# A change to a kernel

A Trainium2 kernel in raw Bass. Each change is traced through the code before it is run; then its result is given, and at the end why.

## The inputs

The reference program's inputs, by name, type and shape:

~~~text
x: float32 [2, 1024, 256]
ctx_768: float32 [2, 77, 192]
L0_attn_W_in: float32 [2064, 256]
L0_attn_b_in: float32 [2064]
L0_attn_in_ln_w: float32 [256]
L0_attn_in_ln_b: float32 [256]
L0_attn_W_out: float32 [256, 512]
L0_attn_out_ln_w: float32 [256]
L0_attn_out_ln_b: float32 [256]
L0_attn_smear_factor: float32 [16]
L0_attn_log_scale: float32 [16]
L0_xattn_Wq: float32 [256, 1024]
L0_xattn_Wk: float32 [192, 1024]
L0_xattn_Wv: float32 [192, 1024]
L0_xattn_Wout: float32 [1024, 256]
L0_xattn_bout: float32 [256]
L0_ffn_gate_w: bfloat16 [32, 256]
L0_ffn_bias: float32 [32]
L0_ffn_W1: bfloat16 [32, 256, 128]
L0_ffn_W3: bfloat16 [32, 256, 128]
L0_ffn_W2: bfloat16 [32, 128, 256]
L0_ffn_sw1: bfloat16 [128, 256]
L0_ffn_sw3: bfloat16 [128, 256]
L0_ffn_sw2: bfloat16 [256, 128]
L1_attn_Wq: float32 [256, 1024]
L1_attn_Wk: float32 [256, 256]
L1_attn_Wv: float32 [256, 256]
L1_attn_Wo: float32 [1024, 256]
L1_xattn_Wq: float32 [256, 256]
L1_xattn_bq: float32 [256]
L1_xattn_Wkv: float32 [512, 192]
L1_xattn_bkv: float32 [512]
L1_xattn_Wo: float32 [256, 256]
L1_xattn_bo: float32 [256]
L1_ffn_Ws1: float32 [256, 128]
L1_ffn_Ws2: float32 [128, 256]
L1_ffn_W1: float32 [8, 256, 128]
L1_ffn_W2: float32 [8, 128, 256]
L1_ffn_Wr: float32 [256, 8]
L2_attn_Wq: float32 [256, 256]
L2_attn_Wk: float32 [256, 256]
L2_attn_Wv: float32 [256, 256]
L2_attn_Wo: float32 [256, 256]
L2_xattn_Wq: float32 [256, 256]
L2_xattn_Wk: float32 [256, 192]
L2_xattn_Wv: float32 [256, 192]
L2_xattn_Wo: float32 [256, 256]
L2_xattn_bo: float32 [256]
L2_ffn_prototypes: float32 [32, 256]
L2_ffn_B: float32 [32, 16, 256]
L2_ffn_A: float32 [32, 256, 16]
L2_ffn_bias: float32 [32, 256]
L2_ffn_temp: float32 []
L3_attn_W_dq: float32 [128, 256]
L3_attn_W_uq: float32 [256, 128]
L3_attn_W_dkv: float32 [128, 256]
L3_attn_W_uk: float32 [256, 128]
L3_attn_W_uv: float32 [256, 128]
L3_attn_W_o: float32 [256, 256]
L3_xattn_g_x: float32 [256]
L3_xattn_b_x: float32 [256]
L3_xattn_g_c: float32 [192]
L3_xattn_b_c: float32 [192]
L3_xattn_Wq: float32 [256, 1024]
L3_xattn_Wk: float32 [192, 1024]
L3_xattn_Wv: float32 [192, 1024]
L3_xattn_Wo: float32 [1024, 256]
L3_ffn_ln_scale: float32 [256]
L3_ffn_ln_bias: float32 [256]
L3_ffn_attn_w: float32 [256, 256]
L3_ffn_attn_b: float32 [256]
L3_ffn_gate_w: float32 [8, 256]
L3_ffn_w1: float32 [8, 256, 1024]
L3_ffn_b1: float32 [8, 1024]
L3_ffn_w2: float32 [8, 1024, 256]
L3_ffn_b2: float32 [8, 256]
L3_ffn_next_w: float32 [256, 256]
L3_ffn_next_b: float32 [256]
~~~

## The kernel

This version passes the check below. Parts that the changes do not touch are left out, as marked.

~~~python
from contextlib import ExitStack, contextmanager
import concourse.bass as bass
from concourse import mybir
F32 = mybir.dt.float32
BF16 = mybir.dt.bfloat16
ALU = mybir.AluOpType
ACT = mybir.ActivationFunctionType
AX = mybir.AxisListType
P = 128
D = 256
DC = D // P
B, T = 2, 1024
N = B * T
NT = N // P
TB = T // P
M = 77
CTX = 192
# ... lines 18 to 33 left out
    def __init__(self, eng, sem, n, turn):
        self.eng, self.sem, self.n, self.turn, self.at = eng, sem, n, turn, 0
# ... lines 36 to 39 left out
    def value(self, at=None):
        return self.turn * self.n + (self.at if at is None else at)
    def wait(self, at=None):
# ... lines 43 to 45 left out
class Phase:
    def __init__(self, k, name):
        self.k, self.name, self.ctx, self.sems, self.s = k, name, ExitStack(), [], {}
    def sb(self, name, shape, dt=F32):
        return self.ctx.enter_context(self.k.nc.sbuf_tensor(f"{self.name}_{name}", shape, dt))
    def sem(self, name):
        s = self.k.nc.alloc_semaphore(f"{self.name}_{name}")
        self.sems.append(s)
        return s
    def sems_of(self, names):
        self.s.update({n: self.sem(n) for n in names.split()})
# ... lines 57 to 66 left out
    def __init__(self, ph, x_in, x_out, xt_out, bias=None, pre=None):
        self.ph, self.x_in, self.x_out, self.xt_out, self.bias, self.pre = ph, x_in, x_out, xt_out, bias, pre
        k = ph.k
        self.y = k.ps[:, 2:4, :].rearrange("p b (t d) -> p (b t) d", d=D)
        self.y_of = lambda g: self.y
        self.own_y = True
        self.by_head = None
        self.tp = k.ps[:, 4:6, :]
        self.xin = ph.sb("xin", [P, GT, D])
        self.r = ph.sb("r", [P, GT, D])
        self.stats = ph.sb("stats", [P, GT, 6])
        self.mv = ph.sb("mv", [P, GT, 2])
        self.ve = ph.sb("ve", [P, GT])
        self.gap = ph.sb("gap", [P, 1])
        self.sd = ph.sb("sd", [P, GT])
        self.rs = ph.sb("rs", [P, GT])
        self.xn = ph.sb("xn", [P, GT, D])
        self.xts = ph.sb("xts", [P, DC, GN])
        ph.sems_of("y_ready xin_ld r_done chain ve_ready sd_ready xn_ready xn_turned xts_ready x_st xt_st")
        self.norms = 2 if pre else 1
        self.n_chain = (self.norms - 1) * (3 * GT + 3) + (bias is not None) + 2 * GT + 1
    def load(self, sp, g):
        ph = self.ph
        after(sp, ph.s["r_done"], g)
        sp.dma_start(self.xin[:], self.x_in[ds(g * GN, GN), :].rearrange("(t p) d -> p t d", p=P)).then_inc(ph.s["xin_ld"], 16)
    def store(self, pool, g):
        ph = self.ph
# ... lines 94 to 102 left out
    def _norm(self, dve, ch, g, n, src, dst, done=None):
        ph = self.ph
# ... lines 105 to 125 left out
        ph = self.ph
# ... lines 127 to 153 left out
        ph = self.ph
# ... lines 155 to 162 left out
        ph = self.ph
# ... lines 164 to 253 left out
    def __init__(self, tiles, scores, mask_at, maxima, exps, turns, values, group, first, last):
        self.tiles, self.scores, self.mask_at, self.maxima, self.exps = tiles, scores, mask_at, maxima, exps
        self.turns, self.values, self.group, self.first, self.last = turns, values, group, first, last
def causal_units(dh):
    per = min(TB, 512 // dh)
    units = []
# ... lines 260 to 270 left out
    units = []
# ... lines 272 to 275 left out
        scores = [(j * step, n_blocks * M, t, kb[0] * M) for j, t in enumerate(tiles)]
        turns = [[(j * step + n * M, M, n * 512 + j * P) for j in range(GT)] for n in range(n_blocks)]
        values = [[(n * 512 + j * P, kb[n]) for n in range(n_blocks)] for j in range(GT)]
        exps = [(j, j * step, j * step + n_blocks * M) for j in range(GT)]
# ... lines 280 to 283 left out
def attention(k, name, units, heads, dk, dh, qt, kt, v_all, o_all, kv_of=1, n_keys=N, key_rows=P):
    nc = k.nc
    cross = units[0].mask_at is None
    HB = min(2, heads)
    turns = heads // HB
    U = len(units)
# ... lines 290 to 293 left out
    before = [sum(len(u.turns) for u in units[:i]) for i in range(U + 1)]
    G = before[-1]
    OG = units[-1].group + 1
    per = units[0].per
    with Phase(k, name) as ph:
        nslot = HB if small else 1
        qs = ph.sb("q", [kd, nslot, kc, N])
        ks = ph.sb("k", [kd, nslot, kc, n_keys])
        vs = ph.sb("v", [key_rows, HB, nblk, dh]) if small else None
        probs = ph.sb("probs", [P, 2, 1024])
        pt = ph.sb("pt", [P, 2, 1024])
        nmax = ph.sb("nmax", [P, 2, GT])
        sums = ph.sb("sums", [P, 2, per])
# ... lines 307 to 310 left out
        S = [k.ps[:, 0:2, :].rearrange("p b c -> p (b c)"), k.ps[:, 2:4, :].rearrange("p b c -> p (b c)")]
        TP = [k.ps[:, 4, :], k.ps[:, 5, :]]
        O = [k.ps[:, 6, :], k.ps[:, 7, :]]
        steps = [(p, u) for p in range(HB) for u in range(U)]
        W = HB * U
        def groups_before(n):
            return (n // U) * G + before[n % U]
        with nc.Block() as block:
# ... lines 319 to 340 left out
                        pool.sem_inc(ph.s["passed"], 1)
                        pool.tensor_copy(vs[:, p, :, :], v_all[0:key_rows, :, ds(kh * dh, dh)]).then_inc(v_ready[p], 1)
            @block.tensor
            def _(pe):
                pe.sem_inc(ph.s["values"], W)
                with times(pe, turns) as t:
                    base = t * W
                    def scores(n):
                        p, i = steps[n]
                        u = units[i]
                        if i == 0:
                            pe.wait_ge(q_ld[p], 16 * t + 16)
                            pe.wait_ge(k_ld[p], 16 * t + 16)
                        pe.wait_ge(ph.s["exps"], base + n + 1)
                        s = S[n % 2]
                        for c0, w, tile, key in u.scores:
                            own = u.mask_at is not None and c0 <= u.mask_at < c0 + w
                            for c in range(kc):
                                ins = pe.matmul(s[:, c0:c0 + w], qs[:, p, c, tile * P:(tile + 1) * P], ks[:, p, c, key:key + w],
                                                start=c == 0, stop=c == kc - 1 and not own)
                            if own:
                                ins = pe.matmul(s[:, u.mask_at:u.mask_at + P], k.ident_b[:], k.mask[:], start=False, stop=True)
                        ins.then_inc(ph.s["scores"], 1)
                    def turn(n):
# ... lines 365 to 368 left out
                        for a, group in enumerate(u.turns):
                            pe.wait_ge(ph.s["moved"], t * (HB * G) + g0 + a + 1)
                            for src, rows, dst in group:
                                at = dst % 512
                                ins = pe.transpose(TP[(g0 + a) % 2][0:rows, at:at + P], probs[:, n % 2, src:src + rows], k.ident[:])
                            ins.then_inc(ph.s["turned"], 1)
                    def values(n):
                        p, i = steps[n]
                        u = units[i]
                        if i == 0 and small:
                            pe.wait_ge(v_ready[p], t + 1)
                        pe.wait_ge(ph.s["moved"], t * (HB * G) + groups_before(n) + len(u.turns) + 2)
                        og = p * OG + u.group
                        if u.first:
                            pe.wait_ge(ph.s["normed"], t * (HB * OG) + og + 1)
                        for j, blocks in enumerate(u.values):
                            o = O[og % 2][:, (u.slot + j) * dh:(u.slot + j + 1) * dh]
                            for a, (src, blk) in enumerate(blocks):
                                v = vs[:, p, blk, :] if small else v_all[0:key_rows, blk, :]
                                ins = pe.matmul(o, pt[0:key_rows, n % 2, src:src + P], v, start=a == 0, stop=a == len(blocks) - 1)
                        ins.then_inc(ph.s["values"], 1)
# ... lines 390 to 399 left out
                act.sem_inc(ph.s["exps"], 2)
# ... lines 401 to 414 left out
            def _(dve):
                dve.sem_inc(ph.s["moved"], 2)
                dve.sem_inc(ph.s["normed"], 2)
                with times(dve, turns) as t:
                    base = t * W
                    def maximum(n):
                        p, i = steps[n]
                        u = units[i]
                        dve.wait_ge(ph.s["scores"], base + n + 1)
                        if cross:
                            w = u.maxima[0][1]
                            src = S[n % 2][:, 0:GT * u.step].rearrange("p (j c) -> p j c", j=GT)[:, :, 0:w]
# ... lines 427 to 430 left out
                    def move(n):
# ... lines 432 to 434 left out
                        dve.wait_ge(ph.s["values"], base + W + max(n - 1, 0))
                        for a, group in enumerate(u.turns):
                            dve.wait_ge(ph.s["turned"], t * (HB * G) + g0 + a + 1)
                            rows = group[0][1]
                            lo, w = group[0][2], len(group) * P
                            dve.tensor_copy(pt[0:rows, n % 2, lo:lo + w], TP[(g0 + a) % 2][0:rows, 0:w]).then_inc(ph.s["moved"], 1)
                    def norm(n):
# ... lines 442 to 446 left out
                        dve.wait_ge(ph.s["exps"], base + n + 3)
                        dve.wait_ge(ph.s["values"], base + W + n + 1)
                        dve.reciprocal(rsum[:, og % 2, :], sums[:, og % 2, :]).then_inc(ph.s["recips"], 1)
                        dve.wait_ge(ph.s["recips"], t * (HB * OG) + og + 1)
                        tile0 = u.tiles[-1] - per + 1
                        src = O[og % 2][:, 0:per * dh].rearrange("p (t d) -> p t d", d=dh)
                        h = t * HB + p
                        dst = o_all[:, tile0:tile0 + per, ds(h * dh, dh)]
                        dve.tensor_tensor(dst, src, rsum[:, og % 2, :, None].to_broadcast([P, per, dh]), ALU.mult).then_inc(ph.s["normed"], 1)
# ... lines 456 to 463 left out
F16 = mybir.dt.float16
class Stack:
    def __init__(self, dh, q_parts, k_parts, rows, max_rows, m0, m_row, m_chunk, q_fill=1.0):
        self.dh, self.q_parts, self.k_parts, self.rows, self.max_rows = dh, q_parts, k_parts, rows, max_rows
        self.m0, self.m_row, self.m_chunk, self.q_fill = m0, m_row, m_chunk, q_fill
STACK_32 = Stack(32, [(0, 0, "h"), (0, 32, "h"), (0, 64, "l")], [(0, 0, "h"), (0, 32, "l"), (0, 64, "h")], [104], 102, 96, 102, 0)
STACK_16 = Stack(16, [(0, 0, "h"), (0, 16, "h"), (0, 32, "l"), (0, 48, "l")], [(0, 0, "h"), (0, 16, "l"), (0, 32, "h"), (0, 48, "l")],
                 [68], 66, 64, 66, 0, q_fill=0.0)
STACK_64 = Stack(64, [(0, 0, "h"), (0, 64, "h"), (1, 0, "l")], [(0, 0, "h"), (0, 64, "l"), (1, 0, "h")], [128, 66], 128, 64, 64, 1)
QC = 512
class Step:
    def __init__(self, turn, batch, q0, heads, firsts, merge, units):
        self.turn, self.batch, self.q0, self.heads = turn, batch, q0, heads
        self.firsts, self.merge, self.units = firsts, merge, units
class First:
    def __init__(self, p, tile, n, step, key, w, chunk, masked):
        self.p, self.tile, self.n, self.step, self.key, self.w, self.chunk, self.masked = p, tile, n, step, key, w, chunk, masked
class Second:
# ... lines 482 to 493 stand in the diff
    for t in range(H // G):
        for b in range(B):
            for c in range(T // QC):
                firsts = [First(p, i, 1, w, d * QC, w, d, d == c)
# ... lines 498 to 504 stand in the diff
    for t in range(H // G):
        for b in range(B):
# ... lines 507 to 513 stand in the diff
    MR = P // G
    own_sums = dh < MR
    C = len(stack.rows)
    R = stack.m_row
    GQ = QC // P
    KR = plan.key_rows
    KH = G if kv_of == 1 else 1
    steps, units = plan.steps, plan.units
# ... lines 522 to 559 stand in the diff
                def load(tb):
                    st = steps[2 * tb]
                    slot = tb % LOADS
                    if tb >= LOADS:
                        sp.wait_ge(s_["b_done"], PR * plan.first_unit[2 * (tb - LOADS) + 2])
                    h0, b = st.heads[0], st.batch
                    sp.sem_inc(s_["loading"], 1)
                    hk = h0 // kv_of
                    for c, r0, part in stack.q_parts:
                        rows = q[part][h0 * dh:(h0 + G) * dh].rearrange("(h d) n -> d h n", d=dh)
                        for g in range(GB):
                            sp.dma_start(qs[r0:r0 + dh, slot, c, g, :, :], rows[:, :, b * T + g * QC:b * T + (g + 1) * QC]).then_inc(ld[slot], 16)
                    for c, r0, part in stack.k_parts:
                        rows = kk[part][hk * dh:(hk + KH) * dh].rearrange("(h d) n -> d h n", d=dh)
                        sp.dma_start(ks[r0:r0 + dh, slot, :, c, :], rows[:, :, b * plan.n_keys:(b + 1) * plan.n_keys]).then_inc(ld[slot], 16)
                    if q_pos is not None:
                        for g in range(GB):
                            rows = q_pos[h0:h0 + G, :, b * T + g * QC:b * T + (g + 1) * QC]
                            sp.dma_start(qs[99:102, slot, 0, g, :, :], rows.rearrange("h r n -> r h n")).then_inc(ld[slot], 16)
# ... lines 579 to 625 stand in the diff
                        for j in range(f.n):
                            col = j * f.step
                            q0 = (f.tile + j) * P
                            ins = pe.matmul(sa[:, col:col + f.w], qs[0:stack.max_rows, slot, 0, st.q0 // QC, f.p, q0:q0 + P],
# ... lines 630 to 702 stand in the diff
                    if n >= SLOTS:
                        act.wait_ge(s_["values"], n - SLOTS + 1)
                    for pr in range(PR):
                        x = n * PR + pr
                        act.wait_ge(s_["b_done"], x + 1)
                        act.activation(probs[:, n % SLOTS, 2 * pr:2 * pr + 2, 0:w], SB[x % 2][:, :, 0:w], ACT.Exp).then_inc(s_["exps"], 1)
                    if u.first and s:
                        evacuate(s - 1)
# ... lines 711 to 762 stand in the diff
        tail_bias = ph.sb("bias", [P, D]) if bias is not None else None
        own = [ph.sb("ln_w", [P, D]), ph.sb("ln_b", [P, D])] if pre else None
        tail = Tail(ph, x_in, x_out, xt_out, tail_bias, own)
        w = ph.sb("w", [P, FC, D])
        ph.sems_of("w_ld")
        n_ld = 16 * (1 + (bias is not None) + 2 * bool(pre))
        Y = [k.ps[:, b:b + 2, :].rearrange("p b (t d) -> p (b t) d", d=D) for b in (2, 6)]
        tail.y_of = lambda g: Y[g % 2]
        with nc.Block() as block:
            @block.sync
            def _(sp):
                sp.dma_start(w[:], weight_rows(wo)).then_inc(ph.s["w_ld"], 16)
                tail.load(sp, 0)
                if bias is not None:
# ... lines 777 to 788 left out
            def _(pe):
                pe.wait_ge(ph.s["w_ld"], n_ld)
# ... lines 791 to 805 left out
            def _(dve):
                dve.wait_ge(ph.s["w_ld"], n_ld)
                for g in range(NG):
                    tail.vector(dve, g)
def turn_out(k, name, o_t, dh, MR, x_in, x_out, xt_out):
    nc = k.nc
    FC = o_t.shape[1]
# ... lines 813 to 848 left out
def project_out(k, name, o_all, F, wo, x_in, x_out, xt_out, bias=None, pre=None, gate=None):
    nc = k.nc
    FC = F // P
    with Phase(k, name) as ph:
# ... lines 853 to 856 left out
        gated = ph.sb("gated", [P, 2, GT, F]) if gate is not None else None
        o_cols = ph.sb("o_cols", [P, 2, FC, GN]) if wo is not None else None
        ph.sems_of("w_ld o_ready o_turned o_moved")
        n_ld = 16 * ((wo is not None) + (bias is not None) + 2 * bool(pre))
        TP = [k.ps[:, 0, :], k.ps[:, 1, :]]
        if wo is not None:
            Y = [k.ps[:, b:b + 2, :].rearrange("p b (t d) -> p (b t) d", d=D) for b in (2, 6)]
# ... lines 864 to 867 left out
        with nc.Block() as block:
# ... lines 869 to 892 left out
            def _(pe):
                for g in range(NG):
                    if wo is not None:
                        if gate is not None:
                            pe.wait_ge(ph.s["o_ready"], g + 1)
                        for c in range(FC):
                            after(pe, ph.s["o_moved"], max(g * FC + c - 1, 0))
                            for t in range(GT):
                                rows = gated[:, g % 2, t, :] if gate is not None else o_all[:, g * GT + t, :]
# ... lines 902 to 1018 left out
def l0_self_attention(k, x_in, x_out, xt_out):
    nc, a = k.nc, k.a
    H, E = 16, 512
    DH = E // H
    EC = E // P
# ... lines 1024 to 1027 left out
    with ExitStack() as keep:
        v_all = keep.enter_context(nc.sbuf_tensor("l0_v_all", [P, NT, E], F32))
        gate = keep.enter_context(nc.sbuf_tensor("l0_gate", [P, EC, N], F32))
        with Phase(k, "l0p") as ph:
            w = ph.sb("w", [P, DC, 4 * E + H])
            bc = ph.sb("bc", [P, 3 * EC])
            by = ph.sb("by", [H, 1])
# ... lines 1035 to 1039 left out
            st = ph.sb("st", [P, 2, T])
# ... lines 1041 to 1043 left out
            ones = ph.sb("ones", [H, T])
            pos = ph.sb("pos", [H, T])
            rest = ph.sb("rest", [H, 2, T])
# ... lines 1047 to 1055 left out
            DONE = 1 + CH + EC + TB
# ... lines 1057 to 1196 left out
        with nc.sbuf_tensor("l0_o_t", [P, EC, N], F32) as o_t:
# ... lines 1198 to 1200 left out
    def __init__(self, parts, kind, scale=1.0, bias=None, dsts=None, n_dst=0, dst=None, needs=0, head=None):
        self.head = head
        self.parts, self.kind, self.scale, self.bias, self.dsts, self.n_dst, self.dst, self.needs = \
            parts, kind, scale, bias, dsts, n_dst, dst, needs
# ... lines 1205 to 1210 left out
def project_in(k, ph, xt, xs, jobs, loads, rope=None, split=False):
    nc = k.nc
    NJ = len(jobs)
    assert NJ % 2 == 0
    st = ph.sb("st", [P, 2, T])
# ... lines 1216 to 1220 left out
    slot = [k.ps[:, 0:2, :].rearrange("p b c -> p (b c)"), k.ps[:, 2:4, :].rearrange("p b c -> p (b c)")]
    stores = [j for j in range(NJ) if jobs[j].kind == "store"]
    keeps = [j for j in range(NJ) if jobs[j].kind == "keep"]
    firsts = [j for j in range(NJ) if jobs[j].kind == "first"]
    rows = [j for j in range(NJ) if jobs[j].kind == "rows"]
    R = len(firsts)
    out_of = [[sum(jobs[i].n_dst for i in range(j) if i % 2 == s and jobs[i].kind == "store") for j in range(NJ + 1)] for s in range(2)]
    with nc.Block() as block:
# ... lines 1229 to 1270 left out
        def _(act):
            act.wait_ge(ph.s["w_ld"], 16 * len(loads))
            with act.Fori(0, B) as b:
                for j, job in enumerate(jobs):
# ... lines 1275 to 1293 left out
                    else:
                        F = job.parts[0][1]
# ... lines 1296 to 1345 left out
def l1_self_attention(k, x_in, x_out, xt_out):
    nc, a = k.nc, k.a
    H, KV, DH = 16, 4, 64
# ... lines 1349 to 1396 left out
        MR = 2 * DH
        v_all = keep.enter_context(nc.sbuf_tensor("l3_v_all", [P, NT, H * MR], F32))
        o_t = keep.enter_context(nc.sbuf_tensor("l3_o_t", [P, H * MR // P, N], F32))
# ... lines 1400 to 1461 left out
        st = ph.sb("st", [P, FC, NM])
# ... lines 1463 to 1468 left out
            rows = ph.sb("rows", [M, B, CTX])
# ... lines 1470 to 1474 left out
        split = isinstance(kt, dict)
# ... lines 1476 to 1577 left out
    stack = None if shared_keys else {16: STACK_16, 64: STACK_64}[DH]
# ... lines 1579 to 1584 left out
        G = 4 if DH <= 32 else 2
# ... lines 1586 to 1665 left out
        before = ph.sb("before", [P, P])
        ones = ph.sb("ones", [P, P])
# ... lines 1668 to 1671 left out
        total, inv = ph.sb("total", [P, NT]), ph.sb("inv", [P, NT])
# ... lines 1673 to 1797 left out
def experts(k, name, E, acc, gates, xt_all, w1, w2, w3=None, half=False):
    nc = k.nc
    I = P
    gated = w3 is not None
# ... lines 1802 to 1814 left out
        Y = [k.ps[:, 4 + 2 * s:6 + 2 * s, :].rearrange("p b (t d) -> p (b t) d", d=D) for s in range(2)]
        xs = [x_parts[:, i] for i in range(2)] if half else [xt_all]
        hs = [h_parts[:, i] for i in range(2)] if half else [hid]
        LEAD = 2
# ... lines 1819 to 1828 left out
                        sp.sem_inc(ph.s["loading"], 1)
# ... lines 1830 to 1918 left out
                    def add(i):
                        s, g = i // NG, i % NG
                        dve.wait_ge(ph.s["y_done"], NG * e + i + 1 + 2 * NG)
                        dve.wait_ge(ph.s["added"], NG * e + max(i + 2 - 1, 0))
                        for j in range(GT):
                            t = g * GT + j
                            ins = dve.scalar_tensor_tensor(out=acc[:, t, :], in0=Y[i % 2][:, j, :], scalar=gates[:, t, ds(e + s, 1)],
                                                           in1=acc[:, t, :], op0=ALU.mult, op1=ALU.add)
                        ins.then_inc(ph.s["added"], 1)
# ... lines 1928 to 1957 left out
        ones = ph.sb("ones", [P, P])
# ... lines 1959 to 1964 left out
        least, total, inv = ph.sb("least", [P, NT]), ph.sb("total", [P, NT]), ph.sb("inv", [P, NT])
# ... lines 1966 to 2049 left out
def l2_feed_forward(k, x_in, x_out, xt_out):
    nc, a = k.nc, k.a
    E, R = 32, 16
    ER = E * R
    RC = ER // P
# ... lines 2055 to 2064 left out
            cols = ph.sb("cols", [P, RC, P])
# ... lines 2066 to 2133 left out
def l3_feed_forward(k, x_in, x_out, xt_out):
    nc, a = k.nc, k.a
    E, HID = 8, 1024
    HC = HID // P
    TW = 2 * P
    norm_columns(k, "f3n", x_in, k.xnt, a["L3_ffn_ln_scale"], a["L3_ffn_ln_bias"])
    with ExitStack() as keep:
        y_all = keep.enter_context(nc.sbuf_tensor("f3_y_all", [P, NT, D], F32))
        with Phase(k, "f3") as ph:
# ... lines 2143 to 2145 left out
            w1, w2 = ph.sb("w1", [P, 2, DC, HID]), ph.sb("w2", [P, 2, HC, D])
# ... lines 2147 to 2154 left out
            with nc.Block() as block:
# ... lines 2156 to 2219 left out
                def _(dve):
                    dve.wait_ge(ph.s["c_ld"], 64)
                    with dve.Fori(0, E // 2) as t:
                        for s in range(2):
# ... lines 2224 to 2232 left out
                            for c in range(DC):
                                dve.tensor_scalar(eo[:, c, :], k.ps[:, 5, c * TW:(c + 1) * TW], b2[:, s, c:c + 1], None, ALU.add).then_inc(ph.s["eo_ready"], 1)
                            dve.wait_ge(ph.s["y_mm"], e + 3)
                            dve.wait_ge(ph.s["y_ready"], e)
                            dve.tensor_tensor(pre[:], k.ps[:, 6, :].rearrange("p (j d) -> p j d", d=D), bnx[:, None, :].to_broadcast([P, 2, D]), ALU.add).then_inc(ph.s["pre_ready"], 1)
        add_and_norm(k, "f3o", y_all, x_in, x_out, xt_out)
class Kernel:
    def __init__(self, nc, a):
        self.nc, self.a = nc, a
        self.ps = nc.alloc_psum_tensor("ps", [P, 8, 512], F32)
        self.ident = nc.alloc_sbuf_tensor("ident", [P, P], F32)
        self.ident_b = nc.alloc_sbuf_tensor("ident_b", [P, P], BF16)
        self.mask = nc.alloc_sbuf_tensor("mask", [P, P], BF16)
        self.mask_t = nc.alloc_sbuf_tensor("mask_t", [P, P], BF16)
        self.x = [self.dram("x0", [N, D]), self.dram("x1", [N, D])]
        self.xt = self.dram("xt", [D, N])
        self.xnt = self.dram("xnt", [D, N])
    def dram(self, name, shape, dt=F32):
        return self.nc.dram_tensor(name, tuple(shape), dt).ap()
def constants(k):
    nc = k.nc
    with Phase(k, "const") as ph:
        ph.sems_of("ld conv")
        idf = ph.sb("idf", [P, 2, P])
        with nc.Block() as block:
            @block.sync
            def _(sp):
                sp.dma_start(k.ident[:], k.a["c_ident"]).then_inc(ph.s["ld"], 16)
# ... lines 2261 to 2264 left out
            def _(dve):
                dve.wait_ge(ph.s["ld"], 48)
                dve.tensor_copy(k.ident_b[:], k.ident[:]).then_inc(ph.s["conv"], 1)
                dve.tensor_copy(k.mask[:], idf[:, 0, :]).then_inc(ph.s["conv"], 1)
                dve.tensor_copy(k.mask_t[:], idf[:, 1, :]).then_inc(ph.s["conv"], 1)
# ... lines 2270 to 2272 left out
def build(nc, a, out, stages):
# ... lines 2274 to 2276 left out
    for n, stage in enumerate(stages):
        last = n == len(stages) - 1
# ... lines 2279 to 2281 left out
def layouts(i):
    import numpy as np
    def cols(v):
        return np.ascontiguousarray(np.reshape(v, (-1, P)).T)
    def rows(v, n=P):
        return np.ascontiguousarray(np.broadcast_to(np.reshape(v, (1, -1)), (n, np.size(v))))
    def by_halves(w):
        return w.reshape(D, -1, 4, 32, 2).transpose(0, 1, 4, 2, 3).reshape(D, -1)
    def kv(w, n):
        return w.reshape((16, 2, 16) + w.shape[1:])[:, n].reshape((256,) + w.shape[1:])
    freq = np.float32(1.0) / np.float32(10000.0) ** (np.arange(0, 64, 2, dtype=np.float32) / np.float32(64))
    angle = np.tile(freq, 4)[:, None] * np.arange(T, dtype=np.float32)[None, :]
    rope = [(f(angle.astype(np.float64)) * 64 ** -0.25).astype(np.float32) for f in (np.cos, np.sin)]
    c = {k: np.asarray(v) for k, v in i.items()}
    r = {
# ... lines 2297 to 2302 stand in the diff
        "L0_attn_W_in": c["L0_attn_W_in"].T,
        "L0_attn_b_col": cols(np.concatenate([c["L0_attn_b_in"][:1024], c["L0_attn_b_in"][1536:2048]])),
        "L0_attn_b_y": c["L0_attn_b_in"][2048:].reshape(16, 1),
        "L0_attn_b_row": rows(c["L0_attn_b_in"][1024:1536]),
        "L0_attn_by_head": np.stack([cols(np.repeat(c["L0_attn_smear_factor"], 32)), cols(np.repeat(c["L0_attn_log_scale"], 32))], 1),
        "L0_attn_W_out": c["L0_attn_W_out"].T,
        "L0_attn_out_ln_w": rows(c["L0_attn_out_ln_w"]),
        "L0_attn_out_ln_b": rows(c["L0_attn_out_ln_b"]),
        "c_before": np.triu(np.ones((P, P), np.float32), 1),
        "L0_ffn_gate_w": c["L0_ffn_gate_w"].T,
        "L0_ffn_bias": rows(c["L0_ffn_bias"]),
        "L0_ffn_W1": np.concatenate([c["L0_ffn_W1"], c["L0_ffn_sw1"].T[None]]),
        "L0_ffn_W3": np.concatenate([c["L0_ffn_W3"], c["L0_ffn_sw3"].T[None]]),
        "L0_ffn_W2": np.concatenate([c["L0_ffn_W2"], c["L0_ffn_sw2"].T[None]]),
        "L1_ffn_W1": np.concatenate([c["L1_ffn_W1"], c["L1_ffn_Ws1"][None]]),
# ... lines 2318 to 2382 left out
~~~

## The check

Each version is built for the chip and then run in the instruction-level simulator with its race detector on. The run must end, and the outputs must be finite and agree with the reference within bounds. A version can fail by a data race, a semaphore race, a deadlock, NaN or inf, wrong values, a read of memory that it has not written, or a refusal by the build. The simulator fills memory that was never written with NaN and refuses most reads of bytes that still belong to an earlier tile.

## Change 1, to the kernel above

~~~diff
--- before.py
+++ after.py
@@ -482,12 +482,45 @@
     def __init__(self, key, vb, off, masked, first, last):
         self.key, self.vb, self.off, self.masked, self.first, self.last = key, vb, off, masked, first, last
 class Plan:
-    def __init__(self, steps, key_rows, n_keys):
+    def __init__(self, steps, key_rows, n_keys, lead, invert_at, spread_at):
         self.steps, self.key_rows, self.n_keys = steps, key_rows, n_keys
+        self.lead, self.invert_at, self.spread_at = lead, invert_at, spread_at
         self.units = [(s, u) for s, st in enumerate(steps) for u in st.units]
         self.first_unit = [sum(len(st.units) for st in steps[:s]) for s in range(len(steps) + 1)]
-        self.first_item = [sum(len(st.firsts) + 1 for st in steps[:s]) for s in range(len(steps) + 1)]
         self.merges = [sum(st.merge for st in steps[:s]) for s in range(len(steps) + 1)]
+    def maxima(self, s):
+        n = len(self.steps[s].firsts)
+        return [("max", s, i) for i in range(n)] + [("turn", s, n)]
+    def lay(self, PR, C, ones):
+        S = len(self.steps)
+        items, beside = [], [[[] for _ in range(PR + 2)] for _ in self.units]
+        def add(what):
+            items.append(what)
+            return len(items) - 1
+        before = [add(it) for s in range(self.lead) for it in self.maxima(s)]
+        for s, st in enumerate(self.steps):
+            todo = self.maxima(s + self.lead) if s + self.lead < S else []
+            cost = [0.15 + st.firsts[0].w / 900 if it[0] == "max" else 0.7 for it in todo]
+            if s >= self.spread_at:
+                at = len(todo) * 2 // 5
+                todo.insert(at, ("spread", s - self.spread_at, 0))
+                cost.insert(at, 0.8)
+            parts = []
+            for n in range(self.first_unit[s], self.first_unit[s + 1]):
+                w = QC - self.units[n][1].off
+                after_ = self.units[n + 1][1] if n + 1 < len(self.units) else None
+                w1 = QC - after_.off if after_ else 0
+                parts += [(n, k, 2 * C * w1) for k in range(PR)] + [(n, PR, 4 * w)] + ([(n, PR + 1, 4 * w)] if ones else [])
+            total, done, spent, all_cost = sum(p[2] for p in parts), 0, 0, sum(cost)
+            for n, k, c in parts:
+                done += c
+                while todo and (spent + cost[0] / 2) * total <= done * all_cost:
+                    spent += cost.pop(0)
+                    beside[n][k].append(add(todo.pop(0)))
+            for it in todo:
+                beside[parts[-1][0]][parts[-1][1]].append(add(it))
+        rest = [add(("spread", s, 0)) for s in range(S - self.spread_at, S)]
+        return items, before, beside, rest
 def causal_plan(H, G):
     gq = QC // P
     steps = []
@@ -498,7 +531,7 @@
                           for d in range(c + 1) for p in range(G) for i in range(gq) for w in [QC if d < c else (i + 1) * P]]
                 units = [Second(j * P, b * TB + j, max(0, j * P - c * QC), j >= c * gq, j == 0, j == (c + 1) * gq - 1) for j in range((c + 1) * gq)]
                 steps.append(Step(t, b, c * QC, range(t * G, (t + 1) * G), firsts, c > 0, units))
-    return Plan(steps, P, T)
+    return Plan(steps, P, T, 2, 1, 2)
 def context_plan(H, G):
     gq = QC // P
     steps = []
@@ -507,7 +540,7 @@
             for c in range(T // QC):
                 firsts = [First(p, 0, gq, P, 0, M, 0, False) for p in range(G)]
                 steps.append(Step(t, b, c * QC, range(t * G, (t + 1) * G), firsts, False, [Second(0, b, 0, False, True, True)]))
-    return Plan(steps, M, M)
+    return Plan(steps, M, M, 4, 2, 4)
 def packed_attention(k, name, plan, G, stack, q, kk, v_all, o_t, kv_of=1, q_pos=None, k_pos=None, gate=None):
     nc = k.nc
     dh = stack.dh
@@ -522,38 +555,43 @@
     S, U = len(steps), len(units)
     PR = G // 2
     GB = T // QC
+    LEAD, INV, SPR = plan.lead, plan.invert_at, plan.spread_at
     SLOTS = 3
-    LOADS = 3
+    LOADS = LEAD // 2 + 2
+    KEEP = SPR + 1
+    RAW = SPR + 2
     TBS = S // 2
+    YC = G * QC // P
     n_ld = len(stack.q_parts) * GB + len(stack.k_parts) + (GB + 1 if q_pos is not None else 0)
-    assert S % 4 == 0
-    beside = [[] for _ in range(U)]
-    for s in range(S - 2):
-        n0, n1 = plan.first_unit[s], plan.first_unit[s + 1]
-        items = len(steps[s + 2].firsts) + 1
-        for i in range(items):
-            beside[n0 + i * (n1 - n0) // items].append((s + 2, i))
-    QR = 4
+    items, before, beside, rest = plan.lay(PR, C, not own_sums)
+    turned_at = {s: a + 1 for a, (what, s, i) in enumerate(items) if what == "turn"}
+    spread_of = {s: a + 1 for a, (what, s, i) in enumerate(items) if what == "spread"}
+    invert_after = [[s for s in range(S) if s + INV < S and plan.first_unit[s + INV + 1] - 1 == n] for n in range(U)]
     with Phase(k, name) as ph:
         qs = ph.sb("qs", [P, LOADS, C, GB, G, QC], F16)
         ks = ph.sb("ks", [P, LOADS, KH, C, plan.n_keys], F16)
         probs = ph.sb("probs", [KR, SLOTS, G, QC])
-        nmax = ph.sb("nmax", [P, 2, 2, G, GQ])
-        mh, ml = ph.sb("mh", [G * GQ, 2, P], F16), ph.sb("ml", [G * GQ, 2, P], F16)
-        o_raw = ph.sb("o_raw", [P, 2, QC])
+        nmax = ph.sb("nmax", [P, LEAD, 2, G, GQ])
+        mh, ml = ph.sb("mh", [G * GQ, LEAD, P], F16), ph.sb("ml", [G * GQ, LEAD, P], F16)
+        o_raw = ph.sb("o_raw", [P, RAW, QC])
         sums = None if own_sums else ph.sb("sums", [P, 2, QC])
-        rinv = ph.sb("rinv", [P, 2, QC])
         ones = None if own_sums else ph.sb("ones", [KR, MR])
-        spread = ph.sb("spread", [P, G, MR]) if own_sums else None
-        ph.sems_of("filled a_done maxed merged split b_done exps values evac spreads recips scaled normed loading passed")
+        y_col, r_col = ph.sb("y_col", [P, KEEP, YC]), ph.sb("r_col", [P, KEEP, YC])
+        r_row = ph.sb("r_row", [G, KEEP, QC])
+        spread = ph.sb("spread", [G, P])
+        ph.sems_of("filled a_done maxed merged split b_done exps values evac recips loading gated")
         ld = [ph.sem(f"ld{i}") for i in range(LOADS)]
-        m_ld = [ph.sem(f"m_ld{i}") for i in range(2)]
+        m_ld = [ph.sem(f"m_ld{i}") for i in range(LEAD)]
+        y_ld = [ph.sem(f"y_ld{i}") for i in range(KEEP)]
+        r_ld = [ph.sem(f"r_ld{i}") for i in range(KEEP)]
         SA = [k.ps[:, i, :] for i in range(2)]
         SB = [k.ps[0:KR, 2 + 2 * i:4 + 2 * i, :] for i in range(2)]
-        X, Y = k.ps[:, 6, :], k.ps[:, 7, :]
+        X = [k.ps[:, 6, :], k.ps[:, 7, :] if own_sums else k.ps[:, 6, :]]
+        Y = k.ps[:, 7, :]
+        NX = 2 if own_sums else 1
         s_ = ph.s
         EV = 1 if own_sums else 2
-        n_fill = 2 * LOADS + 1
+        n_fill = 2 * LOADS + (0 if own_sums else 1)
         with nc.Block() as block:
             @block.sync
             def _(sp):
@@ -579,47 +617,51 @@
                         sp.dma_start(ks[96:99, slot, :, 0, :], k_pos[h0:h0 + G, :, b * T:(b + 1) * T].rearrange("h r n -> r h n")).then_inc(ld[slot], 16)
                 def maximum_rows(s):
                     st = steps[s]
-                    sp.wait_ge(s_["maxed"], plan.first_item[s + 1])
+                    sp.wait_ge(s_["maxed"], turned_at[s])
                     for i, m in enumerate((mh, ml)):
-                        sp.dma_start(qs[R + i:R + i + 1, (s // 2) % LOADS, stack.m_chunk, st.q0 // QC, :, :], m[:, s % 2, :]).then_inc(m_ld[s % 2], 16)
+                        sp.dma_start(qs[R + i:R + i + 1, (s // 2) % LOADS, stack.m_chunk, st.q0 // QC, :, :], m[:, s % LEAD, :]).then_inc(m_ld[s % LEAD], 16)
                 sp.wait_ge(s_["filled"], n_fill)
+                sp.dma_start(spread[:], k.a["c_spread"][0:G, :] if G == 4 else k.a["c_spread"][4:4 + G, :]).then_inc(s_["loading"], 16)
                 for tb in range(min(LOADS, TBS)):
                     load(tb)
                 for s in range(S):
                     maximum_rows(s)
-                    if s % 2 and s >= 3 and (s - 3) // 2 + LOADS < TBS:
-                        load((s - 3) // 2 + LOADS)
+                    tb = (s - LEAD - 1) // 2 + LOADS
+                    if s >= LEAD and s % 2 and tb < TBS:
+                        load(tb)
             @block.gpsimd
             def _(pool):
                 for i in range(LOADS):
                     pool.memset(qs[stack.m0:R + 2, i, stack.m_chunk, :, :, :], stack.q_fill).then_inc(s_["filled"], 1)
                     pool.memset(ks[stack.m0:R + 2, i, :, stack.m_chunk, :], 1.0).then_inc(s_["filled"], 1)
-                pool.wait_ge(s_["filled"], 2 * LOADS)
-                if own_sums:
-                    pool.tensor_copy(spread[:], k.ident[:].rearrange("p (g r) -> p g r", r=MR)[:, :, dh:dh + 1].to_broadcast([P, G, MR])).then_inc(s_["filled"], 1)
-                else:
+                if not own_sums:
+                    pool.wait_ge(s_["filled"], 2 * LOADS)
                     pool.memset(ones[:], 1.0).then_inc(s_["filled"], 1)
                 pool.wait_ge(s_["filled"], n_fill)
-                for s in range(S):
-                    st = steps[s]
-                    b0 = st.batch * T + st.q0
-                    out = o_t[:, st.turn, b0:b0 + QC]
-                    pool.wait_ge(s_["recips"], QR * (s + 1))
-                    last = pool.tensor_tensor(out, o_raw[:, s % 2, :], rinv[:, s % 2, :], ALU.mult)
-                    if gate is not None:
-                        last.then_inc(s_["scaled"], 1)
-                        pool.wait_ge(s_["scaled"], s + 1)
-                        last = pool.tensor_tensor(out, out, gate[:, st.turn, b0:b0 + QC], ALU.mult)
-                    last.then_inc(s_["normed"], 1)
+                for n in range(S + INV - 1):
+                    if n < S:
+                        s, st = n, steps[n]
+                        pool.wait_ge(s_["evac"], EV * (s + 1))
+                        rows = o_raw[dh:P:MR, s % RAW, :] if own_sums else sums[0:P:MR, s % 2, :]
+                        pool.dma_start(y_col[:, s % KEEP, :], rows).then_inc(y_ld[s % KEEP], 16)
+                        if gate is not None:
+                            b0 = st.batch * T + st.q0
+                            raw = o_raw[:, s % RAW, :]
+                            pool.tensor_tensor(raw, raw, gate[:, st.turn, b0:b0 + QC], ALU.mult).then_inc(s_["gated"], 1)
+                    s = n - INV + 1
+                    if s >= 0:
+                        pool.wait_ge(s_["recips"], s + 1)
+                        pool.dma_start(r_row[:, s % KEEP, :], r_col[:, s % KEEP, :]).then_inc(r_ld[s % KEEP], 16)
             @block.tensor
             def _(pe):
-                def first(s, i):
-                    st, a = steps[s], plan.first_item[s] + i
+                def item(a):
+                    what, s, i = items[a]
+                    st = steps[s]
                     slot = (s // 2) % LOADS
                     sa = SA[a % 2]
-                    if i == 0 and s % 2 == 0:
-                        pe.wait_ge(ld[slot], 16 * n_ld * (s // 2 // LOADS + 1))
-                    if i < len(st.firsts):
+                    if what == "max":
+                        if i == 0 and s % 2 == 0:
+                            pe.wait_ge(ld[slot], 16 * n_ld * (s // 2 // LOADS + 1))
                         if a >= 2:
                             pe.wait_ge(s_["maxed"], a - 1)
                         f = st.firsts[i]
@@ -630,73 +672,82 @@
                                             ks[0:stack.max_rows, slot, f.p if KH > 1 else 0, 0, f.key:f.key + f.w], start=True, stop=not f.masked)
                         if f.masked:
                             ins = pe.matmul(sa[:, f.w - P:f.w], k.ident_b[:], k.mask[:], start=False, stop=True)
-                    else:
+                    elif what == "turn":
                         pe.wait_ge(s_["maxed"], a)
                         if st.merge:
                             pe.wait_ge(s_["merged"], plan.merges[s + 1])
-                        ins = pe.transpose(sa[0:G * GQ, 0:P], nmax[:, s % 2, 0, :, :].rearrange("p g t -> p (g t)"), k.ident[:])
+                        ins = pe.transpose(sa[0:G * GQ, 0:P], nmax[:, s % LEAD, 0, :, :].rearrange("p g t -> p (g t)"), k.ident[:])
+                    else:
+                        pe.wait_ge(s_["maxed"], a - 1)
+                        pe.wait_ge(r_ld[s % KEEP], 16 * (s // KEEP + 1))
+                        ins = pe.matmul(sa, spread[:], r_row[:, s % KEEP, :], start=True, stop=True)
                     ins.then_inc(s_["a_done"], 1)
-                def scores(n):
+                def scores(n, pr):
                     s, u = units[n]
                     st = steps[s]
                     slot = (s // 2) % LOADS
-                    if u.first:
-                        pe.wait_ge(m_ld[s % 2], 32 * (s // 2 + 1))
+                    if u.first and pr == 0:
+                        pe.wait_ge(m_ld[s % LEAD], 32 * (s // LEAD + 1))
                     w = QC - u.off
-                    for pr in range(PR):
-                        x = n * PR + pr
-                        if x >= 2:
-                            pe.wait_ge(s_["exps"], x - 1)
-                        for half in range(2):
-                            p = 2 * pr + half
-                            for d, r in enumerate(stack.rows):
-                                ins = pe.matmul(SB[x % 2][:, half, 0:w], ks[0:r, slot, p if KH > 1 else 0, d, u.key:u.key + KR], qs[0:r, slot, d, st.q0 // QC, p, u.off:QC],
-                                                start=d == 0, stop=d == C - 1 and not u.masked)
-                            if u.masked:
-                                ins = pe.matmul(SB[x % 2][:, half, 0:P], k.ident_b[:], k.mask_t[:], start=False, stop=True)
-                        ins.then_inc(s_["b_done"], 1)
+                    x = n * PR + pr
+                    if x >= 2:
+                        pe.wait_ge(s_["exps"], x - 1)
+                    for half in range(2):
+                        p = 2 * pr + half
+                        for d, r in enumerate(stack.rows):
+                            ins = pe.matmul(SB[x % 2][:, half, 0:w], ks[0:r, slot, p if KH > 1 else 0, d, u.key:u.key + KR],
+                                            qs[0:r, slot, d, st.q0 // QC, p, u.off:QC], start=d == 0, stop=d == C - 1 and not u.masked)
+                        if u.masked:
+                            ins = pe.matmul(SB[x % 2][:, half, 0:P], k.ident_b[:], k.mask_t[:], start=False, stop=True)
+                    ins.then_inc(s_["b_done"], 1)
                 def values(n):
                     s, u = units[n]
-                    st = steps[s]
                     w = QC - u.off
                     pe.wait_ge(s_["exps"], PR * (n + 1))
-                    if u.first and s:
-                        pe.wait_ge(s_["evac"], EV * s)
-                    for p, h in enumerate(st.heads):
+                    if u.first and s >= NX:
+                        pe.wait_ge(s_["evac"], EV * (s - NX + 1))
+                    for p, h in enumerate(steps[s].heads):
                         v = v_all[0:KR, u.vb, (h // kv_of) * MR:(h // kv_of + 1) * MR]
-                        ins = pe.matmul(X[p * MR:(p + 1) * MR, u.off:QC], v, probs[:, n % SLOTS, p, 0:w], start=u.first, stop=u.last)
+                        ins = pe.matmul(X[s % 2][p * MR:(p + 1) * MR, u.off:QC], v, probs[:, n % SLOTS, p, 0:w], start=u.first, stop=u.last)
+                    if own_sums:
+                        ins.then_inc(s_["values"], 1)
+                def totals(n):
+                    s, u = units[n]
+                    w = QC - u.off
+                    for p in range(G):
+                        ins = pe.matmul(Y[p * MR:(p + 1) * MR, u.off:QC], ones[:], probs[:, n % SLOTS, p, 0:w], start=u.first, stop=u.last)
+                    ins.then_inc(s_["values"], 1)
+                pe.wait_ge(s_["filled"], n_fill)
+                pe.wait_ge(s_["loading"], 17)
+                for a in before:
+                    item(a)
+                for pr in range(PR):
+                    scores(0, pr)
+                for n in range(U):
+                    for pr in range(PR):
+                        if n + 1 < U:
+                            scores(n + 1, pr)
+                        for a in beside[n][pr]:
+                            item(a)
+                    values(n)
+                    for a in beside[n][PR]:
+                        item(a)
                     if not own_sums:
-                        for p in range(G):
-                            ins = pe.matmul(Y[p * MR:(p + 1) * MR, u.off:QC], ones[:], probs[:, n % SLOTS, p, 0:w], start=u.first, stop=u.last)
-                    ins.then_inc(s_["values"], 1)
-                def spread_sums(s):
-                    pe.wait_ge(s_["evac"], s + 1)
-                    if s:
-                        pe.wait_ge(s_["recips"], QR * s)
-                    pe.matmul(Y, spread[:].rearrange("p g r -> p (g r)"), o_raw[:, s % 2, :], start=True, stop=True).then_inc(s_["spreads"], 1)
-                pe.wait_ge(s_["filled"], n_fill)
-                for s in range(2):
-                    for i in range(len(steps[s].firsts) + 1):
-                        first(s, i)
-                scores(0)
-                for n in range(U):
-                    if n + 1 < U:
-                        scores(n + 1)
-                    for s, i in beside[n]:
-                        first(s, i)
-                    values(n)
-                    if own_sums and units[n][1].first and units[n][0]:
-                        spread_sums(units[n][0] - 1)
-                if own_sums:
-                    spread_sums(S - 1)
+                        totals(n)
+                    for a in beside[n][PR + 1]:
+                        item(a)
+                for a in rest:
+                    item(a)
             @block.scalar
             def _(act):
                 def evacuate(s):
                     act.wait_ge(s_["values"], plan.first_unit[s + 1])
-                    if s >= 2:
-                        act.wait_ge(s_["normed"], s - 1)
-                    act.activation(o_raw[:, s % 2, :], X, ACT.Copy).then_inc(s_["evac"], 1)
+                    if s >= RAW:
+                        act.wait_ge(s_["maxed"], spread_of[s - RAW])
+                    act.activation(o_raw[:, s % RAW, :], X[s % 2], ACT.Copy).then_inc(s_["evac"], 1)
                     if not own_sums:
+                        if s >= 2:
+                            act.wait_ge(y_ld[(s - 2) % KEEP], 16 * ((s - 2) // KEEP + 1))
                         act.activation(sums[:, s % 2, :], Y, ACT.Copy).then_inc(s_["evac"], 1)
                 for n, (s, u) in enumerate(units):
                     w = QC - u.off
@@ -711,52 +762,44 @@
                 evacuate(S - 1)
             @block.vector
             def _(dve):
-                def first(s, i):
-                    st, a = steps[s], plan.first_item[s] + i
+                def item(a):
+                    what, s, i = items[a]
+                    st = steps[s]
                     sa = SA[a % 2]
                     dve.wait_ge(s_["a_done"], a + 1)
-                    if i < len(st.firsts):
+                    if what == "max":
                         f = st.firsts[i]
                         src = sa[:, 0:f.w] if f.n == 1 else sa[:, 0:f.n * f.step].rearrange("p (t m) -> p t m", m=f.step)[:, :, 0:f.w]
-                        dve.tensor_reduce(nmax[:, s % 2, f.chunk, f.p, f.tile:f.tile + f.n], src, AX.X, ALU.max, negate=True).then_inc(s_["maxed"], 1)
+                        dve.tensor_reduce(nmax[:, s % LEAD, f.chunk, f.p, f.tile:f.tile + f.n], src, AX.X, ALU.max, negate=True).then_inc(s_["maxed"], 1)
                         if st.merge and i == len(st.firsts) - 1:
                             dve.wait_ge(s_["maxed"], a + 1)
-                            both = [nmax[:, s % 2, c, :, :] for c in range(2)]
+                            both = [nmax[:, s % LEAD, c, :, :] for c in range(2)]
                             dve.tensor_tensor(both[0], both[0], both[1], ALU.min).then_inc(s_["merged"], 1)
+                    elif what == "turn":
+                        if s >= LEAD:
+                            dve.wait_ge(m_ld[s % LEAD], 32 * (s // LEAD))
+                        dve.tensor_copy(mh[:, s % LEAD, :], sa[0:G * GQ, 0:P]).then_inc(s_["split"], 1)
+                        dve.wait_ge(s_["split"], s + 1)
+                        dve.tensor_tensor(ml[:, s % LEAD, :], sa[0:G * GQ, 0:P], mh[:, s % LEAD, :], ALU.subtract).then_inc(s_["maxed"], 1)
                     else:
-                        if s >= 2:
-                            dve.wait_ge(m_ld[s % 2], 32 * (s // 2))
-                        dve.tensor_copy(mh[:, s % 2, :], sa[0:G * GQ, 0:P]).then_inc(s_["split"], 1)
-                        dve.wait_ge(s_["split"], s + 1)
-                        dve.tensor_tensor(ml[:, s % 2, :], sa[0:G * GQ, 0:P], mh[:, s % 2, :], ALU.subtract).then_inc(s_["maxed"], 1)
-                def invert(s, i):
-                    if i == 0:
-                        if own_sums:
-                            dve.wait_ge(s_["spreads"], s + 1)
-                        else:
-                            dve.wait_ge(s_["evac"], EV * (s + 1))
-                        if s >= 2:
-                            dve.wait_ge(s_["normed"], s - 1)
-                    cols = slice(i * P, (i + 1) * P)
-                    src = Y[:, cols] if own_sums else sums[:, s % 2, cols]
-                    dve.reciprocal(rinv[:, s % 2, cols], src).then_inc(s_["recips"], 1)
-                for s in range(2):
-                    for i in range(len(steps[s].firsts) + 1):
-                        first(s, i)
-                left = []
+                        b0 = st.batch * T + st.q0
+                        dve.wait_ge(s_["gated"] if gate is not None else s_["evac"], s + 1 if gate is not None else EV * s + 1)
+                        dve.tensor_tensor(o_t[:, st.turn, b0:b0 + QC], sa, o_raw[:, s % RAW, :], ALU.mult).then_inc(s_["maxed"], 1)
+                def invert(s):
+                    dve.wait_ge(y_ld[s % KEEP], 16 * (s // KEEP + 1))
+                    dve.reciprocal(r_col[:, s % KEEP, :], y_col[:, s % KEEP, :]).then_inc(s_["recips"], 1)
+                for a in before:
+                    item(a)
                 for n in range(U):
-                    for s, i in beside[n]:
-                        first(s, i)
-                        if left:
-                            invert(*left.pop(0))
-                    if units[n][1].first and units[n][0]:
-                        left += [(units[n][0] - 1, i) for i in range(QR)]
-                    if n + 1 == U or units[n + 1][1].first:
-                        for s, i in left:
-                            invert(s, i)
-                        left = []
-                for i in range(QR):
-                    invert(S - 1, i)
+                    for part in beside[n]:
+                        for a in part:
+                            item(a)
+                    for s in invert_after[n]:
+                        invert(s)
+                for s in range(max(S - INV, 0), S):
+                    invert(s)
+                for a in rest:
+                    item(a)
 def project_columns(k, name, o_t, FC, wo, x_in, x_out, xt_out, bias=None, pre=None):
     nc = k.nc
     with Phase(k, name) as ph:
@@ -2297,6 +2340,7 @@
         "c_ident": np.eye(P, dtype=np.float32),
         "c_mask": np.where(np.arange(P)[None, :] > np.arange(P)[:, None], np.float32(-1e30), np.float32(0)),
         "c_mask_t": np.where(np.arange(P)[:, None] > np.arange(P)[None, :], np.float32(-1e30), np.float32(0)),
+        "c_spread": np.concatenate([np.repeat(np.eye(4, dtype=np.float32), 32, 1), np.repeat(np.eye(2, dtype=np.float32), 64, 1)]),
         "x": c["x"].reshape(N, D),
         "L0_attn_in_ln_w": cols(c["L0_attn_in_ln_w"]),
         "L0_attn_in_ln_b": cols(c["L0_attn_in_ln_b"]),
~~~

### Trace

1. Hunks in order.
 - `Plan`: gains `lead, invert_at, spread_at`, loses `first_item`. `lay` builds one global item list of kinds max, turn and spread.
 - Plans: causal gets 2, 1, 2; context gets 4, 2, 4.
 - `packed_attention` setup: LOADS = LEAD//2+2, KEEP = SPR+1, RAW = SPR+2. New buffers are `y_col`, `r_col` and `r_row`; `spread` is now [G, P] in every phase; `rinv` goes. `y_ld` and `r_ld` arrive; X takes banks 6 and 7 when `own_sums`, else bank 6 with Y in 7.
 - SP: loads `c_spread`, and the load schedule changes.
 - Pool: two small DMAs per step, and the gate multiply in place on `o_raw`.
 - PE: items interleave by part, and `totals` splits from `values`.
 - ACT: `evacuate` gets new waits.
 - DVE: spread items write `o_t`; `invert` works on columns.
 - Layouts: `c_spread`, 4 rows plus 2, so [6, 128].

2. Item numbering. Does every item raise `maxed` exactly once, as `turned_at` and `spread_of` assume? Max does so in `tensor_reduce`, turn in the subtract, spread in the `o_t` multiply; `split` and `merged` are separate. PE and DVE both walk `before`, then `beside[n][0..]`, then `rest`, in the order of `add`. The `todo` remainder goes to the last part, so nothing drops. With causal S=16, spreads 0..13 sit in steps 2..15 and 14, 15 in `rest`. The counts agree.

3. SA banks 0 and 1. Item a writes `SA[a % 2]`. Max and spread wait `maxed` a-1, so item a-2 has been read; turn waits a. DVE reads after `a_done` a+1. Spread is [G,128] against [G,512] in fp32, one bank of 512 columns. No overlap remains.

4. The new constant. `spread` is written by an SP DMA raising `loading` by 16, while `load` also does `sp.sem_inc(s_["loading"], 1)`. PE waits 17. Can other increments meet it? Each `load` adds one. With H=16, G=4 gives TBS=8 and G=2 gives TBS=16, so ones alone never reach 17 and the DMA must contribute. Taken as one +16, the wait needs the DMA and the first `sem_inc`. The Trainium skill says DMA completion is really up to sixteen single increments, so 14 of those plus the three early ones could meet 17. That is a residual doubt if the simulator splits them; if the increment is whole, the wait is determined.

5. Sums to reciprocals. `pool.dma_start(y_col[:, s % KEEP, :], rows)` moves G×512 into 128×(G·4): for G=4, 2048 elements each side. The reverse DMA uses the same flat order, so head g returns to row g. Source rows `o_raw[dh:P:MR]` step partitions in dim 0 (16, 48, 80, 112 for dh=16). The existing `maximum_rows` DMA also reshapes 16×128 to one row.
 Both `spread[:]` and `r_row` start at partition 0 with G partitions, and the constant rows 0:4 or 4:6 fit G=4 or 2.

6. Gate in place. Pool issues the `y_col` DMA and immediately multiplies `raw` in place. Does the DMA still read `o_raw`? Only if `own_sums`. The gate is allocated in L0, where DH=32, E=512 and `l0_v_all` has width E, so 16 heads × MR=32; dh < MR is false and the DMA reads `sums`. The gated call itself is left out, but those shapes match only this case. DVE waits `gated` s+1 before reading. The suspicion closes.

7. Slot reuse, causal KEEP=3, RAW=4.
 - `y_col` slot 0 at s=3: Pool passed `recips` 3 at n=2, so invert(0) has read it.
 - `r_col` at s=3: invert(3) sits at the end of step 4; spread(0) was in step 2, and DVE waited its `a_done`, which PE raised after `r_ld`.
 - `r_row` at s=3: its DMA follows `recips` 4, hence after spread(0)'s matmul.
 - `o_raw` at s=4: ACT waits `spread_of[0]`, and that chain includes the gate and the y DMA.
 - `sums` at s=2: ACT waits `y_ld[0]` 16.
 Context, KEEP=5, RAW=6, INV=2: invert(5) follows unit 7; spread(0) is in step 4. Also ordered.

8. X and Y. With `own_sums`, step 2 reuses bank 6 and waits `evac` 1, the evacuation of step 0. Otherwise step s waits 2s, both copies of step s-1, before `values`, and `totals` follows on PE. `evacuate` waits for `values` increments, now on `totals` when ones are used. ACT reads no bank still being written.
 Scores: PR=2, unit n+1, pr=1 waits `exps` 2n+2, meaning unit n is exponentiated; ACT can provide it first. `probs` has three slots and ACT waits `values` n-2.

9. Deadlock. Spread(s-2) in step s needs invert(s-2), at the end of step s-1 in DVE order; that needs `y_ld(s-2)`, from evac(s-2), which ACT issues after the first exps of step s-1. PE has already issued those scores. Pool at n issues y(n), then waits `recips` n+1 in the causal plan; the next evacuation feeds no earlier inversion. ACT evac(s) waits `y_ld(s-2)`, needing at most `recips` s-2, invert(s-3) at the end of step s-2. No cycle.
 Tail: causal invert(15) comes from evac(15), then `rest`. Context Pool runs n to S, ending at s=S-1. DVE does S-2 and S-1 after the loop, so every DMA has its wait.

10. Loads and maxima. Causal s=3 loads tb=3 after steps 0 and 1 finish; the items needing it run in step 4. Context s=5 loads tb=4, first needed in step 4 as step 8's maxima. `maximum_rows(5)` belongs to step 1, so SP is not stuck. `nmax`, `mh` and `m_ld` use `s % LEAD`; maxima(s+LEAD) run in step s after turn(s), and DVE waits `m_ld` 32*(s//LEAD) before rewriting `mh`. PE's wait precedes any later increment.

11. Space and legality. In L0, the three kept tensors take 98304 bytes, `qs`, `ks` and `probs` 24576 each if KH=4, `o_raw` 8192, `r_row` 6144, `sums` 4096; with the small ones about 193 KB against about 212,800 usable. Pool touches only SBUF, and the spread multiply takes one PSUM input.

12. Forecast. The riskiest new access is the in-place gate multiply beside the y DMA, closed by `rows` being `sums` whenever MR equals dh. The mixed `loading` count is the remaining doubt; 17 exceeds every sum of ones. The version is expected to pass.

Verdict before the run: it passes the check (chance of passing: 73 in 100).

### Result

The version failed with a semaphore race.

~~~text
SemaphoreRace: SP (I-902) increments semaphore 110:l0a_loading from 17 to 18 and is not ordered after PE (I-1141)'s wait for it >= 17, which can be met by SP (I-888) (incremented it to 16) and also by SP (I-888) (incremented it to 16) and this update: on hardware the wait may pass after either.
~~~

## Trying a fix

The message sets SP's I-902, which takes `loading` from 17 to 18, against PE's wait for at least 17 (I-1141); I-888, named with a rise to 16, is likely the `c_spread` DMA. Change 1 gave that DMA's +16 to the semaphore that `load` raises with `sp.sem_inc(s_["loading"], 1)`. PE needs the DMA plus any one load mark. SP issues the marks without waiting for the DMA, so the second load's mark may come before or after the 16 lands, and before or after PE's wait. It is ordered after neither. Step 4 left the split increment as a doubt: with the DMA's 16 in parts, a later mark can stand in for a missing part. The constant needs a semaphore that nothing else raises, with a wait for 16. Dropping to 16 on `loading` would still mix both sources. No other printed wait in this function mixes a DMA's count with engine marks.

~~~diff
--- before.py
+++ after.py
@@ -580,5 +580,5 @@
         r_row = ph.sb("r_row", [G, KEEP, QC])
         spread = ph.sb("spread", [G, P])
-        ph.sems_of("filled a_done maxed merged split b_done exps values evac recips loading gated")
+        ph.sems_of("filled a_done maxed merged split b_done exps values evac recips loading gated spread_ld")
         ld = [ph.sem(f"ld{i}") for i in range(LOADS)]
         m_ld = [ph.sem(f"m_ld{i}") for i in range(LEAD)]
@@ -622,5 +622,5 @@
                         sp.dma_start(qs[R + i:R + i + 1, (s // 2) % LOADS, stack.m_chunk, st.q0 // QC, :, :], m[:, s % LEAD, :]).then_inc(m_ld[s % LEAD], 16)
                 sp.wait_ge(s_["filled"], n_fill)
-                sp.dma_start(spread[:], k.a["c_spread"][0:G, :] if G == 4 else k.a["c_spread"][4:4 + G, :]).then_inc(s_["loading"], 16)
+                sp.dma_start(spread[:], k.a["c_spread"][0:G, :] if G == 4 else k.a["c_spread"][4:4 + G, :]).then_inc(s_["spread_ld"], 16)
                 for tb in range(min(LOADS, TBS)):
                     load(tb)
@@ -719,5 +719,5 @@
                     ins.then_inc(s_["values"], 1)
                 pe.wait_ge(s_["filled"], n_fill)
-                pe.wait_ge(s_["loading"], 17)
+                pe.wait_ge(s_["spread_ld"], 16)
                 for a in before:
                     item(a)
~~~

`spread_ld` is raised once per phase, by the one DMA, so PE's wait for 16 has a single way to be met and no later increment exists. The load marks stay on `loading`, on which no printed line waits any more. The cost is one more semaphore per phase. The first fault stopped the run early, so a slot-reuse race or a wrong value in the new reciprocal path could still show; the printed chains for those looked ordered. Chance of passing: 80 in 100.

The patched version passed the check.

The run confirms that `spread_ld`, raised by the DMA alone, cures the race, and no fault hidden behind it showed in the simulator; the patched version was not run on a chip. Nothing of change 1 is given up and no order beyond the needed wait is added. PE no longer waits for a load mark there, but the first max item still waits for `ld[slot]`. The cost is one semaphore.

## Why change 1 failed

The message objects that the increment "is not ordered after" the wait. A safe rule, for a wait for at least a count: keep an increment that the wait does not count ordered after that wait, or after the increments that the wait counts. Before the change `loading` carried only the ones of `load`, and no printed line waited for it. The old `spread` was made by Pool and counted on `filled`, whose wait for `n_fill` asked for every increment there was.

On a chip the count is loose too. The Trainium skill's DMA page says the 16 arrives in parts and that only the full count means landed; 14 parts and three ones make 17. But the first max item also waits for `ld[slot]`, whose strongly ordered increments may cover the earlier write, so harm is unclear; not run.

The trace in hindsight. Step 4 went wrong. It asked "Can other increments meet it?" and closed on "ones alone never reach 17 and the DMA must contribute". That shows the DMA is necessary for the wait, not that the set of increments meeting it is fixed. It never asked whether the second and third ones are held until PE has passed.

The printed code shows they are not. In the causal plan `load(tb)` runs three times (`LOADS = LEAD // 2 + 2`) before `maximum_rows` first makes SP wait on `maxed`, so the total can be 17, 18 or 19 around the wait.

The step's own line that 14 parts and three ones could meet 17 came near the finding. It was set aside as "a residual doubt if the simulator splits them". Its "if the increment is whole, the wait is determined" is true, but the increment arrives in parts. Step 12's "17 exceeds every sum of ones" is true, but it again shows only that the DMA is needed, so it does not settle the wait.

To carry over. When a change adds a DMA to a semaphore that another instruction also increments, list every increment that can land before the wait passes. A threshold that needs the DMA is not enough if later increments are ordered neither after the wait nor after the increments it counts.
